# A change to a kernel

A Trainium2 kernel in Tile. Each change is traced through the code before it is run; then its result is given, and at the end why.

## The inputs

The reference program's inputs, by name, type and shape:

~~~text
L0_attn_X: float32 [2, 2048, 512]
L0_attn_ln_g: float32 [512]
L0_attn_ln_b: float32 [512]
L0_attn_Wq: float32 [512, 512]
L0_attn_bq: float32 [512]
L0_attn_Wk: float32 [512, 512]
L0_attn_bk: float32 [512]
L0_attn_Wv: float32 [512, 512]
L0_attn_bv: float32 [512]
L0_attn_Wo: float32 [512, 512]
L0_attn_bo: float32 [512]
L0_ffn_gate_up_packed: int32 [2816, 64]
L0_ffn_gate_up_scales: float16 [4, 2816]
L0_ffn_down_packed: int32 [512, 176]
L0_ffn_down_scales: float16 [11, 512]
~~~

## The kernel

This version passes the check below.

~~~python
import math
from contextlib import ExitStack
import concourse.bass as bass
import concourse.tile as tile
from concourse import mybir
from concourse.masks import make_identity
from concourse._compat import with_exitstack
F32 = mybir.dt.float32
F32R = mybir.dt.float32r
F16 = mybir.dt.float16
BF16 = mybir.dt.bfloat16
FP8 = mybir.dt.float8e4
I32 = mybir.dt.int32
AF = mybir.ActivationFunctionType
ALU = mybir.AluOpType
AX = mybir.AxisListType
PSUM = bass.MemoryType.PSUM
DRAM = bass.MemoryType.DRAM
P = 128
D = 512
TB = 512
NB, S = 2, 2048
NT = NB * S
NBLK = NT // TB
NH, DH = 16, 32
NHG = 4
I = 1408
NIT = I // P
NOT = 2 * NIT
NG = D // P
LN_EPS = 1e-5
RMS_EPS = 1e-6
NEG = -1e30
@with_exitstack
def macaron(ctx, tc, x, ln_g, ln_b, Wq, bq, Wk, bk, Wv, bv, Wo, bo,
            gu_packed, gu_scales, dn_packed, dn_scales, out):
    nc = tc.nc
    xf = x.rearrange("b s d -> (b s) d")
    outf = out.rearrange("b s d -> (b s) d")
    const = ctx.enter_context(tc.tile_pool(name="const", bufs=1))
    dram = ctx.enter_context(tc.tile_pool(name="dram", bufs=1, space=DRAM))
    wgu = ctx.enter_context(tc.tile_pool(name="wgu", bufs=1))
    x1_d = dram.tile([NT, D], F32, name="x1_d")
    wd_d = dram.tile([2, P, NIT, D], F32, name="wd_d")
    q_d = dram.tile([NB, NH, 96, S], F32, name="q_d")
    k_d = dram.tile([NB, NH, 96, S], F32, name="k_d")
    v_d = dram.tile([NT, D], F32, name="v_d")
    av_d = dram.tile([2, D, NT], F32, name="av_d")
    ident = const.tile([P, P], F32, name="ident")
    make_identity(nc, ident)
    ident_h = const.tile([P, P], F16, name="ident_h")
    make_identity(nc, ident_h)
    ident_b = const.tile([P, P], BF16, name="ident_b")
    make_identity(nc, ident_b)
    ones32 = const.tile([P, DH], F32, name="ones32")
    nc.vector.memset(ones32, 1.0)
    mhalf = const.tile([P, 4], F32, name="mhalf")
    nc.vector.memset(mhalf, -0.5)
    mask_qk = const.tile([P, P], BF16, name="mask_qk")
    mask_kq = const.tile([P, P], BF16, name="mask_kq")
    zeros_b = const.tile([P, P], BF16, name="zeros_b")
    nc.vector.memset(zeros_b, 0.0)
    nc.gpsimd.affine_select(out=mask_qk, in_=zeros_b, pattern=[[-1, P]], base=0,
                            channel_multiplier=1, compare_op=ALU.is_ge, fill=NEG)
    nc.gpsimd.affine_select(out=mask_kq, in_=zeros_b, pattern=[[1, P]], base=0,
                            channel_multiplier=-1, compare_op=ALU.is_ge, fill=NEG)
    v_gu = wgu.tile([P, NG, 2 * I], F32R, name="v_gu")
    s_gu = const.tile([P, NOT, NG], F32, name="s_gu")
    s_dn = const.tile([P, 4, NIT], F32, name="s_dn")
    def unpack(pool, W, nt, ng, nm):
        by = pool.tile([P, nt, ng, 2, 16], I32, name=f"by{nm}")
        t1 = pool.tile([P, nt, ng, 16], I32, name=f"t1{nm}")
        t2 = pool.tile([P, nt, ng, 16], I32, name=f"t2{nm}")
        w4 = W.rearrange("p t (g w) -> p t g w", w=16)
        shl, shr, band, bor = (ALU.logical_shift_left, ALU.logical_shift_right,
                               ALU.bitwise_and, ALU.bitwise_or)
        ts_ = nc.vector.tensor_scalar
        ts_(t1, w4, 0x08080808, 4, band, shl)
        ts_(t2, w4, 0x07070707, 2, band, shl)
        for t in range(nt):
            nc.vector.tensor_tensor(by[:, t, :, 0, :], t1[:, t], t2[:, t], bor)
        ts_(t1, w4, 2, 0x1C1C1C1C, shr, band)
        ts_(t2, w4, -0x7F7F7F80, None, band)
        for t in range(nt):
            nc.vector.tensor_tensor(by[:, t, :, 1, :], t1[:, t], t2[:, t], bor)
        return by.rearrange("p t g h w -> p (t g h w)").bitcast(FP8).rearrange(
            "p (t g c) -> p t g c", t=nt, g=ng)
    def load_wdown(wdp):
        wh = wdp.tile([P, NIT, D], F32R, name="wd_hi")
        wl = wdp.tile([P, NIT, D], F32R, name="wd_lo")
        return wh, wl
    def dequant(wd_hi, wd_lo):
        with tc.tile_pool(name="dq", bufs=1) as dq, \
                tc.tile_pool(name="dqd", bufs=4) as dqd, \
                tc.tile_pool(name="dqp", bufs=6, space=PSUM) as dqp, \
                tc.tile_pool(name="dqs", bufs=2, space=PSUM) as dqs:
            W = dq.tile([P, NOT, 64], I32, name="W")
            src = gu_packed.rearrange("(t b h) w -> h b t w", b=64, h=2)
            for h in range(2):
                nc.sync.dma_start(out=W[64 * h:64 * h + 64], in_=src[h])
            sc = dq.tile([NG, 2 * I], F16, name="sc")
            nc.sync.dma_start(out=sc, in_=gu_scales)
            Wd = dq.tile([P, 4, 16 * NIT], I32, name="Wd")
            nc.sync.dma_start(out=Wd, in_=dn_packed.rearrange("(t p) w -> p t w", p=P))
            scd = dq.tile([NIT, D], F16, name="scd")
            nc.sync.dma_start(out=scd, in_=dn_scales)
            scp = dq.tile([NG, NOT, 2, 64], F16, name="scp")
            nc.vector.tensor_copy(scp, sc.rearrange("g (t b h) -> g t h b", b=64, h=2))
            pss = dqs.tile([P, NOT, NG], F16, name="pss", tag="pss")
            for t in range(NOT):
                nc.tensor.transpose(pss[:, t, :], scp[:, t].rearrange("g h b -> g (h b)"),
                                    ident_h[:NG, :NG])
            nc.vector.tensor_copy(s_gu, pss)
            psd = dqs.tile([P, 4, 12], F16, name="psd", tag="pss")
            for t in range(4):
                nc.tensor.transpose(psd[:, t, :NIT], scd[:, t * P:(t + 1) * P],
                                    ident_h[:NIT, :NIT])
            nc.vector.tensor_copy(s_dn, psd[:, :, :NIT])
            by = unpack(dq, W, NOT, NG, "g")
            for t0 in range(0, NOT, 4):
                n = min(4, NOT - t0)
                for g in range(NG):
                    pt = dqp.tile([P, 512], F32, name="pt", tag="pt")
                    for t in range(n):
                        nc.tensor.matmul(out=pt[:, t * P:(t + 1) * P], lhsT=by[:, t0 + t, g, :],
                                         rhs=ident_h, start=True, stop=True)
                    dst = v_gu[:, g, t0 * P:(t0 + n) * P]
                    if g % 2:
                        nc.vector.tensor_scalar(dst, pt[:, :n * P], 64.0, None, ALU.mult)
                    else:
                        nc.scalar.activation(dst, pt[:, :n * P], AF.Copy, scale=64.0)
            byd = unpack(dq, Wd, 4, NIT, "d")
            for it in range(NIT):
                pt = dqp.tile([P, 512], F32, name="pt", tag="pt")
                for t in range(4):
                    dg = dqd.tile([P, P], F16, name="dg", tag="dg")
                    nc.vector.tensor_scalar(dg, ident_h, s_dn[:, t, it:it + 1], None, ALU.mult)
                    nc.tensor.matmul(out=pt[:, t * P:(t + 1) * P], lhsT=byd[:, t, it, :],
                                     rhs=dg, start=True, stop=True)
                nc.scalar.activation(wd_hi[:, it, :], pt, AF.Copy, scale=64.0)
                nc.vector.scalar_tensor_tensor(wd_lo[:, it, :], in0=pt, scalar=64.0,
                                               in1=wd_hi[:, it, :].bitcast(F32),
                                               op0=ALU.mult, op1=ALU.subtract)
    prev = {}
    nosync = mybir.DependencyInfo(mybir.DependencyClass.NoSync, mybir.DependencyReason.DATA)
    def pin(eng, bi):
        if eng in prev:
            tc.add_manual_dep(bi.ins, prev[eng].name, nosync, reason="order")
        prev[eng] = bi.ins
    def mm(ps, lhsT, rhs, start, stop):
        pin('pe', nc.tensor.matmul(out=ps, lhsT=lhsT, rhs=rhs, start=start, stop=stop))
    def tr(ps, src, idn):
        pin('pe', nc.tensor.transpose(ps, src, idn))
    def ln_scale(wk, xs, double):
        st = wk.tile([P, 6], F32, name="st", tag="st", bufs=4)
        nc.vector.bn_stats(st, xs)
        mv = wk.tile([P, 2], F32, name="mv", tag="mv", bufs=4)
        nc.vector.bn_aggr(mv, st)
        var = mv[:, 1:2]
        ve = wk.tile([P, 1], F32, name="ve", tag="ve", bufs=4)
        nc.vector.tensor_scalar(ve, var, LN_EPS, None, ALU.add)
        r1 = wk.tile([P, 1], F32, name="r1", tag="r1", bufs=4)
        nc.gpsimd.tensor_tensor(r1, ve, mhalf[:, 0:1], ALU.pow)
        if not double:
            return mv, r1
        v2 = wk.tile([P, 1], F32, name="v2", tag="v2", bufs=4)
        nc.vector.tensor_tensor(v2, r1, r1, ALU.mult)
        nc.vector.tensor_scalar(v2, v2, var, LN_EPS, ALU.mult, ALU.add)
        r2 = wk.tile([P, 1], F32, name="r2", tag="r2", bufs=4)
        nc.gpsimd.tensor_tensor(r2, v2, mhalf[:, 0:1], ALU.pow)
        nc.vector.tensor_tensor(r2, r2, r1, ALU.mult)
        return mv, r2
    def prep(wk, pp, xt, res, double=False, gT=None, bT=None, before=None):
        hi = wk.tile([P, NG, TB], F32R, name="xhi", tag="xhi")
        lo = wk.tile([P, NG, TB], F32R, name="xlo", tag="xlo")
        res += [hi, lo]
        xns = []
        def trans(s):
            xn, c = xns[s], slice(s * P, (s + 1) * P)
            pt = pp.tile([P, NG, P], F32, name="pt", tag="mm")
            for g in range(NG):
                tr(pt[:, g, :], xn[:, g * P:(g + 1) * P], ident)
                if g < NG - 1:
                    yield
            src = pt
            if double:
                src = wk.tile([P, NG, P], F32, name="xf", tag="xf")
                for g in range(NG):
                    nc.vector.tensor_scalar(src[:, g, :], pt[:, g, :], gT[:, g:g + 1],
                                            bT[:, g:g + 1], ALU.mult, ALU.add)
            nc.scalar.activation(hi[:, :, c], src, AF.Copy)
            eng = nc.gpsimd if double else nc.vector
            eng.tensor_tensor(lo[:, :, c], src, hi[:, :, c].bitcast(F32), ALU.subtract)
            yield
        for s in range(5):
            if s >= 4:
                yield from trans(s - 1)
                continue
            if before is not None:
                yield from before(s)
            mv, r = ln_scale(wk, xt[s], double)
            xn = wk.tile([P, D], F32, name="xn", tag="xn", bufs=2)
            if double:
                dst, srcv = xn, xt[s]
            else:
                dst = xn.rearrange("p (g h b) -> p g h b", g=NG, h=2)
                srcv = xt[s].rearrange("p (g b h) -> p g h b", g=NG, h=2)
            nc.vector.tensor_scalar(dst, srcv, mv[:, 0:1], r, ALU.subtract, ALU.mult)
            xns.append(xn)
            if s >= 1:
                yield from trans(s - 1)
    def filler(gen, total, slots, start=0):
        state = [gen, -start, 0]
        def step(all_=False):
            state[1] += 1
            while state[0] is not None and (all_ or state[2] * (slots - start) < total * state[1]):
                state[2] += 1
                try:
                    next(state[0])
                except StopIteration:
                    state[0] = None
        return step
    def blk(t, b, s):
        return t[b * TB + s * P:b * TB + (s + 1) * P, :]
    def load_x(wk, src, b):
        xt = []
        for s in range(4):
            xt.append(wk.tile([P, D], F32, name="xt", tag="xt", bufs=8))
            nc.sync.dma_start(out=xt[s], in_=blk(src, b, s))
        return xt
    LAG = 2
    DN_SPLIT = (2, 1, 2, 1, 2, 1, 2, 1)
    def ffn_stream(wk, pp, pd, wd_hi, wd_lo, blocks, first, dst, fill):
        pend = []
        def down(b, it, hh, hl, xt, dn):
            for s in range(4):
                c = slice(s * P, (s + 1) * P)
                if it == 0:
                    dn.append(pd.tile([P, D], F32, name=f"dn{s}", tag=f"dn{s}"))
                mm(dn[s], hh[:, c], wd_hi[:, it, :], it == 0, False)
                yield
                mm(dn[s], hh[:, c], wd_lo[:, it, :], False, False)
                yield
                mm(dn[s], hl[:, c], wd_hi[:, it, :], False, it == NIT - 1)
                if it == NIT - 1:
                    y = wk.tile([P, D], F32, name="y", tag="y", bufs=2)
                    nc.scalar.activation(y, dn[s], AF.Copy)
                    ss = wk.tile([P, 1], F32, name="ss", tag="ss", bufs=4)
                    sq = wk.tile([P, D], F32, name="sq", tag="sl")
                    nc.scalar.activation(sq, y, AF.Square, accum_out=ss)
                    nc.vector.tensor_scalar(ss, ss, 4.0 / D, 4.0 * RMS_EPS, ALU.mult, ALU.add)
                    rr = wk.tile([P, 1], F32, name="rr", tag="rr", bufs=4)
                    nc.gpsimd.tensor_tensor(rr, ss, mhalf[:, 0:1], ALU.pow)
                    nc.vector.scalar_tensor_tensor(xt[s], in0=y, scalar=rr, in1=xt[s],
                                                   op0=ALU.mult, op1=ALU.add)
                    nc.sync.dma_start(out=blk(dst, b, s), in_=xt[s])
                yield
        def advance(n):
            for _ in range(n):
                if next(pend[0], 1) == 1:
                    pend.pop(0)
                    return
        cur = first
        for b in blocks:
            xt, hi, lo = cur
            step, nxt = fill(b)
            dn = []
            for it in range(NIT):
                acc = []
                drain = len(pend) >= LAG
                for part in range(2):
                    ot = it + part * NIT
                    a = wk.tile([P, TB], F32, name=f"a{part}", tag=f"a{part}")
                    for g in range(NG):
                        pg = pp.tile([P, TB], F32, name="pg", tag="mm")
                        w = v_gu[:, g, ot * P:(ot + 1) * P]
                        mm(pg, w, hi[:, g, :], True, False)
                        mm(pg, w, lo[:, g, :], False, True)
                        sg = s_gu[:, ot, g:g + 1]
                        if g == 0:
                            nc.scalar.activation(a, pg, AF.Copy, scale=sg)
                        else:
                            nc.vector.scalar_tensor_tensor(a, in0=pg, scalar=sg, in1=a,
                                                           op0=ALU.mult, op1=ALU.add)
                        if drain:
                            advance(DN_SPLIT[4 * part + g])
                        step()
                    acc.append(a)
                    if part == 0:
                        sl = wk.tile([P, TB], F32, name="sl", tag="sl")
                        nc.scalar.activation(sl, a, AF.Silu)
                if drain:
                    assert next(pend[0], 1) == 1
                    pend.pop(0)
                h = wk.tile([P, TB], F32, name="h", tag="h", bufs=1)
                nc.gpsimd.tensor_tensor(h, sl, acc[1], ALU.mult)
                hh = wk.tile([P, TB], F32R, name="hh", tag="hh", bufs=3)
                nc.scalar.activation(hh, h, AF.Copy)
                hl = wk.tile([P, TB], F32R, name="hl", tag="hl", bufs=3)
                nc.gpsimd.tensor_tensor(hl, h, hh.bitcast(F32), ALU.subtract)
                pend.append(down(b, it, hh, hl, xt, dn))
            step(True)
            cur = nxt
        for g in pend:
            for _ in g:
                pass
        return cur
    def run_all(gen):
        for _ in gen:
            pass
    WB = 2 * 3 * NG * D
    with tc.tile_pool(name="wbig", bufs=1) as wbp:
        wd_t = wbp.tile([P, WB], F32R, name="wd_t", tag="w")
        wd_hi = wd_t[:, :NIT * D].rearrange("p (i d) -> p i d", d=D)
        wd_lo = wd_t[:, NIT * D:2 * NIT * D].rearrange("p (i d) -> p i d", d=D)
        dequant(wd_hi, wd_lo)
        nc.sync.dma_start(out=wd_d[0], in_=wd_hi.bitcast(F32))
        nc.sync.dma_start(out=wd_d[1], in_=wd_lo.bitcast(F32))
        with tc.tile_pool(name="wk1", bufs=2) as wk, tc.tile_pool(name="wq", bufs=1) as wqp, \
                tc.tile_pool(name="pp1", bufs=4, space=PSUM) as pp, \
                tc.tile_pool(name="pd1", bufs=1, space=PSUM) as pd:
            gT = wqp.tile([P, NG], F32, name="gT")
            bT = wqp.tile([P, NG], F32, name="bT")
            bqT = wqp.tile([P, NG], F32, name="bqT")
            bkT = wqp.tile([P, NG], F32, name="bkT")
            bvb = wqp.tile([P, D], F32, name="bvb")
            def fill1(b):
                if b < NBLK - 1:
                    nxt = [load_x(wk, xf, b + 1)]
                    return filler(prep(wk, pp, nxt[0], nxt), 16, 84, 40), nxt
                nxt = [load_x(wk, x1_d, 0)]
                return filler(prep(wk, pp, nxt[0], nxt, True, gT, bT), 16, 84, 40), nxt
            cur = [load_x(wk, xf, 0)]
            for t, src in ((gT, ln_g), (bT, ln_b), (bqT, bq), (bkT, bk)):
                nc.sync.dma_start(out=t, in_=src.rearrange("(g p) -> p g", p=P))
            nc.sync.dma_start(out=bvb, in_=bv.rearrange("(o d) -> o d", o=1).broadcast_to([P, D]))
            run_all(prep(wk, pp, cur[0], cur))
            cur = ffn_stream(wk, pp, pd, wd_hi, wd_lo, range(NBLK), cur, x1_d, fill1)
            wq_t = wbp.tile([P, WB], F32R, name="wq_t", tag="w")
            ws = []
            for i, W in enumerate((Wq, Wk, Wv)):
                wf = wk.tile([P, NG, D], F32, name="wf", tag="wf", bufs=1)
                nc.sync.dma_start(out=wf, in_=W.rearrange("(g p) d -> p g d", p=P))
                wh, wl = (wq_t[:, (2 * i + k) * NG * D:(2 * i + k + 1) * NG * D]
                          .rearrange("p (g d) -> p g d", d=D) for k in range(2))
                nc.scalar.activation(wh, wf, AF.Copy)
                nc.vector.tensor_tensor(wl, wf, wh.bitcast(F32), ALU.subtract)
                ws.append((wh, wl))
            for b in range(NBLK):
                xt, hi, lo = cur
                nxt = []
                step = lambda all_=False: None
                if b + 1 < NBLK:
                    nxt = [load_x(wk, x1_d, b + 1)]
                    step = filler(prep(wk, pp, nxt[0], nxt, True, gT, bT), 16, 130)
                bb, t0 = b // (S // TB), (b % (S // TB)) * TB
                def three(ps, L, R):
                    k = 0
                    for x_, y_ in ((0, 0), (0, 1), (1, 0)):
                        for g in range(NG):
                            mm(ps, L[x_](g), R[y_](g), k == 0, k == 3 * NG - 1)
                            k += 1
                            step()
                for w, (wt, bias) in enumerate(((ws[0], bqT), (ws[1], bkT))):
                    for f in range(4):
                        ps = pp.tile([P, TB], F32, name="ps", tag="mm")
                        three(ps, [lambda g, W=W: W[:, g, f * P:(f + 1) * P] for W in wt],
                              [lambda g, X=X: X[:, g, :] for X in (hi, lo)])
                        qh = wk.tile([P, TB], F32R, name="qh", tag="hh", bufs=3)
                        ql = wk.tile([P, TB], F32R, name="ql", tag="hl", bufs=3)
                        nc.scalar.activation(qh, ps, AF.Identity, bias=bias[:, f:f + 1])
                        nc.vector.scalar_tensor_tensor(ql, in0=ps, scalar=bias[:, f:f + 1],
                                                       in1=qh.bitcast(F32), op0=ALU.add,
                                                       op1=ALU.subtract)
                        dst = (q_d, k_d)[w][bb, 4 * f:4 * f + 4, :, t0:t0 + TB]
                        rows = ((qh, 0), (ql, 1), (qh, 2)) if w == 0 else \
                            ((qh, 0), (qh, 1), (ql, 2))
                        for srct, r in rows:
                            nc.sync.dma_start(out=dst[:, 32 * r:32 * r + 32, :],
                                              in_=srct.bitcast(F32))
                for s in range(4):
                    ps = pp.tile([P, TB], F32, name="ps", tag="mm")
                    three(ps, [lambda g, X=X: X[:, g, s * P:(s + 1) * P] for X in (hi, lo)],
                          [lambda g, W=W: W[:, g, :] for W in ws[2]])
                    vt = wk.tile([P, D], F32, name="vt", tag="a0")
                    nc.vector.tensor_tensor(vt, ps, bvb, ALU.add)
                    nc.sync.dma_start(out=v_d[b * TB + s * P:b * TB + (s + 1) * P, :], in_=vt)
                step(True)
                cur = nxt
    NJ = S // TB
    scale = 1.0 / math.sqrt(DH)
    with tc.tile_pool(name="kp", bufs=6) as kp, tc.tile_pool(name="qp", bufs=4) as qp, \
            tc.tile_pool(name="vp", bufs=3) as vp, tc.tile_pool(name="pt", bufs=6) as ptp, \
            tc.tile_pool(name="ac", bufs=1) as acp, tc.tile_pool(name="wk3", bufs=1) as wk, \
            tc.tile_pool(name="psA", bufs=3, space=PSUM) as psA, \
            tc.tile_pool(name="psB", bufs=3, space=PSUM) as psB, \
            tc.tile_pool(name="psC", bufs=1, space=PSUM) as psC:
        onesr = acp.tile([2, TB], F32R, name="onesr")
        onesf = acp.tile([2, TB], F32, name="onesf")
        nc.vector.memset(onesf, 1.0)
        nc.vector.tensor_copy(onesr, onesf)
        steps = [(b, hg, j) for b in range(NB) for hg in range(NHG) for j in range(NJ)]
        ktiles, vtiles, qtiles = {}, {}, {}
        def load_qk(b, hg, j):
            kt = kp.tile([98, 4, TB], F32R, name="kt", tag="kt")
            nc.sync.dma_start(out=kt[0:96].bitcast(F32),
                              in_=k_d[b, 4 * hg:4 * hg + 4, :, j * TB:(j + 1) * TB]
                              .rearrange("h r t -> r h t"))
            for h in range(4):
                nc.sync.dma_start(out=kt[96:98, h, :].bitcast(F32), in_=onesr.bitcast(F32))
            ktiles[b, hg, j] = kt
            qt = qp.tile([98, 4, TB], F32R, name="qt", tag="qt")
            nc.sync.dma_start(out=qt[0:96].bitcast(F32),
                              in_=q_d[b, 4 * hg:4 * hg + 4, :, j * TB:(j + 1) * TB]
                              .rearrange("h r t -> r h t"))
            qtiles[b, hg, j] = qt
        def load_v(b, hg, i):
            vt = vp.tile([P, 8, P], F32, name="vt", tag="vt")
            nc.sync.dma_start(
                out=vt, in_=v_d[b * S + i * 8 * P:b * S + (i + 1) * 8 * P, hg * P:(hg + 1) * P]
                .rearrange("(k p) d -> p k d", p=P))
            vtiles[b, hg, i] = vt
        def pass_a():
            todo = []
            for i, (b, hg, j) in enumerate(steps):
                if i == 0:
                    load_qk(*steps[0])
                if i + 1 < len(steps):
                    load_qk(*steps[i + 1])
                qt = qtiles[b, hg, j]
                mx = wk.tile([P, 16, NJ], F32, name="mx", tag="mx", bufs=2)
                for h in range(4):
                    for qs in range(4):
                        lq = qt[0:96, h, qs * P:(qs + 1) * P]
                        for c in range(j + 1):
                            pa = psA.tile([P, TB], F32, name="pa", tag="pa")
                            kt = ktiles[b, hg, c]
                            if c < j:
                                w = TB
                                mm(pa, lq, kt[0:96, h, :], True, True)
                            else:
                                w = (qs + 1) * P
                                m = max(w, 256)
                                mm(pa[:, :m], lq, kt[0:96, h, :m], True, False)
                                mm(pa[:, w - P:w], ident_b, mask_qk, False, True)
                            pin('dve', nc.vector.tensor_reduce(mx[:, 4 * h + qs, c:c + 1],
                                                               pa[:, :w], AX.X, ALU.max))
                            if todo and next(todo[0], 1) == 1:
                                todo.pop(0)
                            yield w
                todo.append(put_max(qt, mx, j + 1))
            for g in todo:
                run_all(g)
        def put_max(qt, mx, nch):
            yield
            m = mx[:, :, 0]
            if nch > 1:
                m = wk.tile([P, 16], F32, name="m", tag="m", bufs=2)
                pin('dve', nc.vector.tensor_reduce(m, mx[:, :, :nch], AX.X, ALU.max))
            yield
            yield
            pm = psB.tile([P, TB], F32, name="pm", tag="st")
            tr(pm[0:16, 0:P], m, ident)
            mh = wk.tile([16, P], F32R, name="mh", tag="mh", bufs=2)
            ml = wk.tile([16, P], F32R, name="ml", tag="ml", bufs=2)
            pin('act', nc.scalar.activation(mh, pm[0:16, 0:P], AF.Copy, scale=-1.0))
            pin('dve', nc.vector.scalar_tensor_tensor(
                ml, in0=pm[0:16, 0:P], scalar=-1.0, in1=mh.bitcast(F32), op0=ALU.mult,
                op1=ALU.subtract))
            for r, t in ((96, mh), (97, ml)):
                nc.sync.dma_start(out=qt[r:r + 1].bitcast(F32)
                                  .rearrange("o h (s q) -> o (h s) q", q=P),
                                  in_=t.bitcast(F32))
        def den_mm(den, src, c, start, stop):
            for h in range(4):
                mm(den[h * 32:(h + 1) * 32, c:], ones32, src[:, h, c:], start, stop)
        ON_POOL = {4: (0, 1, 2, 3), 8: (0, 1, 3, 4, 6), 12: (0, 1, 3, 4, 6, 7, 9, 10),
                   16: (0, 1, 3, 4, 6, 7, 9, 10, 12, 13)}
        def pass_b():
            units = [(s, k) for s in steps for k in range(4 * (s[2] + 1))]
            state = {}
            def scores(s, k, h):
                b, hg, j = s
                r = k - 4 * j
                q0 = P * max(r, 0)
                c0 = min(q0, TB - 256)
                kt, qt = ktiles[b, hg, k // 4], qtiles[s]
                if h == 0:
                    state[s, k] = ptp.tile([P, 4, TB], F32, name="p", tag="p"), q0
                p = state[s, k][0]
                st = psB.tile([P, TB], F32, name="st", tag="st")
                mm(st[:, c0:], kt[:, h, (k % 4) * P:(k % 4 + 1) * P], qt[:, h, c0:], True, r < 0)
                if r >= 0:
                    mm(st[:, q0:q0 + P], ident_b, mask_kq, False, True)
                pin('act', nc.scalar.activation(p[:, h, q0:], st[:, q0:], AF.Exp, scale=scale))
                return TB - q0
            def finish(s, avs, den, acc):
                b, hg, j = s
                new = den is None
                if new:
                    den = psC.tile([P, TB], F32, name="den", tag="den")
                den_mm(den, acc, 0, new, True)
                rec = wk.tile([P, TB], F32, name="rec", tag="rec", bufs=2)
                pin('act', nc.scalar.activation(rec, den, AF.Copy))
                yield
                for c in range(0, TB, P):
                    pin('dve', nc.vector.reciprocal(rec[:, c:c + P], rec[:, c:c + P]))
                    yield
                pin('pool', nc.gpsimd.tensor_tensor(avs, avs, rec, ALU.mult))
                yield
                yield
                ah = wk.tile([P, TB], F32R, name="ah", tag="ah")
                al = wk.tile([P, TB], F32R, name="al", tag="al")
                pin('act', nc.scalar.activation(ah, avs, AF.Copy))
                yield
                pin('pool', nc.gpsimd.tensor_tensor(al, avs, ah.bitcast(F32), ALU.subtract))
                for i, t in enumerate((ah, al)):
                    nc.sync.dma_start(out=av_d[i, hg * P:(hg + 1) * P,
                                               b * S + j * TB:b * S + (j + 1) * TB],
                                      in_=t.bitcast(F32))
            for h in range(4):
                scores(*units[0], h)
            av = den = acc = None
            late = []
            for i, (s, k) in enumerate(units):
                b, hg, j = s
                n = 4 * (j + 1)
                if i + 1 < len(units):
                    for h in range(2):
                        yield scores(*units[i + 1], h)
                if k == 0:
                    if j == 0:
                        load_v(b, hg, 0)
                        load_v(b, hg, 1)
                    av = psC.tile([P, TB], F32, name="av", tag="av")
                    den, acc, nden = None, None, 0
                p, q0 = state.pop((s, k))
                v = vtiles[b, hg, k // 8]
                for h in range(4):
                    mm(av[h * 32:(h + 1) * 32, q0:], v[:, k % 8, h * 32:(h + 1) * 32],
                       p[:, h, q0:], k == 0, k == n - 1)
                if k == 1 and late:
                    next(late[-1])
                for _ in range(len(late) if k > 1 else len(late) - 1):
                    if late and next(late[0], 1) == 1:
                        late.pop(0)
                if k == 0:
                    acc = p
                elif k in ON_POOL[n]:
                    pin('pool', nc.gpsimd.tensor_tensor(acc[:, :, q0:], acc[:, :, q0:],
                                                        p[:, :, q0:], ALU.add))
                else:
                    if nden == 0:
                        den = psC.tile([P, TB], F32, name="den", tag="den")
                    den_mm(den, p, q0, nden == 0, False)
                    nden += 1
                if k == n - 1:
                    avs = wk.tile([P, TB], F32, name="avs", tag="avs", bufs=3)
                    pin('act', nc.scalar.activation(avs, av, AF.Copy))
                    late.append(finish(s, avs, den, acc))
                yield 0
                if i + 1 < len(units):
                    for h in range(2, 4):
                        yield scores(*units[i + 1], h)
            for g in late:
                run_all(g)
        LEAD = 18 * 4 * TB
        ga, gb = pass_a(), pass_b()
        pa_ = pb_ = 0
        while ga is not None or gb is not None:
            if gb is None or (ga is not None and pa_ < pb_ + LEAD):
                w = next(ga, None)
                if w is None:
                    ga = None
                else:
                    pa_ += w
            else:
                w = next(gb, None)
                if w is None:
                    gb = None
                else:
                    pb_ += w
    with tc.tile_pool(name="wd4", bufs=1) as wdp, tc.tile_pool(name="wk4", bufs=2) as wk, \
            tc.tile_pool(name="pp4", bufs=4, space=PSUM) as pp, \
            tc.tile_pool(name="pd4", bufs=1, space=PSUM) as pd:
        bob = wdp.tile([P, D], F32, name="bob")
        nc.sync.dma_start(out=bob, in_=bo.rearrange("(o d) -> o d", o=1).broadcast_to([P, D]))
        wf = wk.tile([P, NG, D], F32, name="wof", tag="at0", bufs=1)
        nc.sync.dma_start(out=wf, in_=Wo.rearrange("(g p) d -> p g d", p=P))
        wo = [wdp.tile([P, NG, D], F32R, name=f"wo{i}") for i in range(2)]
        nc.scalar.activation(wo[0], wf, AF.Copy)
        nc.vector.tensor_tensor(wo[1], wf, wo[0].bitcast(F32), ALU.subtract)
        def load4(b):
            xt = load_x(wk, x1_d, b)
            at = [wk.tile([P, NG, TB], F32R, name=f"at{i}", tag=f"at{i}", bufs=1)
                  for i in range(2)]
            for i in range(2):
                nc.sync.dma_start(out=at[i].bitcast(F32),
                                  in_=av_d[i, :, b * TB:(b + 1) * TB]
                                  .rearrange("(g p) t -> p g t", p=P))
            def oproj(s):
                nc.gpsimd.tensor_tensor(xt[s], xt[s], bob, ALU.add)
                ps = pp.tile([P, D], F32, name="ps", tag="mm")
                k = 0
                for a, w in ((0, 0), (0, 1), (1, 0)):
                    for g in range(NG):
                        mm(ps, at[a][:, g, s * P:(s + 1) * P], wo[w][:, g, :], k == 0, k == 11)
                        k += 1
                        if k < 12:
                            yield
                nc.vector.tensor_tensor(xt[s], xt[s], ps, ALU.add)
                yield
            return xt, oproj
        def prep4(b):
            xt, oproj = load4(b)
            nxt = [xt]
            return prep(wk, pp, xt, nxt, before=oproj), nxt
        g0, cur = prep4(0)
        wd_hi = wdp.tile([P, NIT, D], F32R, name="wd_hi")
        wd_lo = wdp.tile([P, NIT, D], F32R, name="wd_lo")
        for it in range(NIT):
            nc.sync.dma_start(out=wd_hi[:, it, :].bitcast(F32), in_=wd_d[0, :, it, :])
            nc.sync.dma_start(out=wd_lo[:, it, :].bitcast(F32), in_=wd_d[1, :, it, :])
        run_all(g0)
        def fill4(b):
            if b + 1 < NBLK:
                g, nxt = prep4(b + 1)
                return filler(g, 64, 84, 24), nxt
            return (lambda all_=False: None), None
        ffn_stream(wk, pp, pd, wd_hi, wd_lo, range(NBLK), cur, outf, fill4)
_INS = ['L0_attn_X', 'L0_attn_ln_g', 'L0_attn_ln_b', 'L0_attn_Wq', 'L0_attn_bq', 'L0_attn_Wk',
        'L0_attn_bk', 'L0_attn_Wv', 'L0_attn_bv', 'L0_attn_Wo', 'L0_attn_bo',
        'L0_ffn_gate_up_packed', 'L0_ffn_gate_up_scales', 'L0_ffn_down_packed',
        'L0_ffn_down_scales']
_OUTS = [((2, 2048, 512), 'float32')]
def kernel(**inputs):
    import numpy as _np
    import concourse.bacc as _bacc
    import concourse.tile as _tile
    from concourse import mybir as _mybir
    from concourse.bass_utils import run_bass_kernel_spmd as _run
    nc = _bacc.Bacc("TRN2", target_bir_lowering=False, num_devices=1)
    arrays, args = {}, []
    for name in _INS:
        a = _np.ascontiguousarray(inputs[name])
        arrays[f"in_{name}_dram"] = a
        args.append(nc.dram_tensor(f"in_{name}_dram", a.shape, _mybir.dt.from_np(a.dtype), kind="ExternalInput").ap())
    for i, (shape, dtype) in enumerate(_OUTS):
        dt = _mybir.dt.from_np(_np.dtype(dtype))
        args.append(nc.dram_tensor(f"out_{i}_dram", shape, dt, kind="ExternalOutput").ap())
    with _tile.TileContext(nc) as tc:
        macaron(tc, *args)
    r = _run(nc, [arrays], core_ids=[0])
    got = tuple(r.results[0][f"out_{i}_dram"] for i in range(len(_OUTS)))
    return got[0]
~~~

## The check

Each version is built for the chip and then run in the instruction-level simulator with its race detector on. The run must end, and the outputs must be finite and agree with the reference within bounds. A version can fail by a data race, a semaphore race, a deadlock, NaN or inf, wrong values, a read of memory that it has not written, or a refusal by the build. The simulator fills memory that was never written with NaN and refuses most reads of bytes that still belong to an earlier tile. Tile gives a tile its slot at its first write; tiles of one tag take their slots in the order in which the code first writes them, while other ready work may be reordered; a deadlock over slots is found when the kernel is built.

## Change 1, to the kernel above

~~~diff
--- before.py
+++ after.py
@@ -1,5 +1,6 @@
 import math
 from contextlib import ExitStack
+from itertools import accumulate
 import concourse.bass as bass
 import concourse.tile as tile
 from concourse import mybir
@@ -45,25 +46,24 @@
     q_d = dram.tile([NB, NH, 96, S], F32, name="q_d")
     k_d = dram.tile([NB, NH, 96, S], F32, name="k_d")
     v_d = dram.tile([NT, D], F32, name="v_d")
+    rec_d = dram.tile([NB * NHG * (S // TB), 4, TB], F32, name="rec_d")
     av_d = dram.tile([2, D, NT], F32, name="av_d")
     ident = const.tile([P, P], F32, name="ident")
     make_identity(nc, ident)
     ident_h = const.tile([P, P], F16, name="ident_h")
     make_identity(nc, ident_h)
-    ident_b = const.tile([P, P], BF16, name="ident_b")
-    make_identity(nc, ident_b)
     ones32 = const.tile([P, DH], F32, name="ones32")
     nc.vector.memset(ones32, 1.0)
     mhalf = const.tile([P, 4], F32, name="mhalf")
     nc.vector.memset(mhalf, -0.5)
-    mask_qk = const.tile([P, P], BF16, name="mask_qk")
-    mask_kq = const.tile([P, P], BF16, name="mask_kq")
-    zeros_b = const.tile([P, P], BF16, name="zeros_b")
-    nc.vector.memset(zeros_b, 0.0)
-    nc.gpsimd.affine_select(out=mask_qk, in_=zeros_b, pattern=[[-1, P]], base=0,
-                            channel_multiplier=1, compare_op=ALU.is_ge, fill=NEG)
-    nc.gpsimd.affine_select(out=mask_kq, in_=zeros_b, pattern=[[1, P]], base=0,
-                            channel_multiplier=-1, compare_op=ALU.is_ge, fill=NEG)
+    mask_qk = const.tile([P, TB], BF16, name="mask_qk")
+    nc.vector.memset(mask_qk, 0.0)
+    nc.gpsimd.affine_select(out=mask_qk[:, TB - P:], in_=mask_qk[:, TB - P:], pattern=[[-1, P]],
+                            base=0, channel_multiplier=1, compare_op=ALU.is_ge, fill=NEG)
+    cap_kq = const.tile([P, P], F32, name="cap_kq")
+    nc.vector.memset(cap_kq, -NEG)
+    nc.gpsimd.affine_select(out=cap_kq, in_=cap_kq, pattern=[[1, P]], base=0,
+                            channel_multiplier=-1, compare_op=ALU.is_ge, fill=0.0)
     v_gu = wgu.tile([P, NG, 2 * I], F32R, name="v_gu")
     s_gu = const.tile([P, NOT, NG], F32, name="s_gu")
     s_dn = const.tile([P, 4, NIT], F32, name="s_dn")
@@ -396,9 +396,7 @@
             tc.tile_pool(name="psB", bufs=3, space=PSUM) as psB, \
             tc.tile_pool(name="psC", bufs=1, space=PSUM) as psC:
         onesr = acp.tile([2, TB], F32R, name="onesr")
-        onesf = acp.tile([2, TB], F32, name="onesf")
-        nc.vector.memset(onesf, 1.0)
-        nc.vector.tensor_copy(onesr, onesf)
+        nc.vector.memset(onesr.bitcast(F32), 1.0)
         steps = [(b, hg, j) for b in range(NB) for hg in range(NHG) for j in range(NJ)]
         ktiles, vtiles, qtiles = {}, {}, {}
         def load_qk(b, hg, j):
@@ -420,8 +418,22 @@
                 out=vt, in_=v_d[b * S + i * 8 * P:b * S + (i + 1) * 8 * P, hg * P:(hg + 1) * P]
                 .rearrange("(k p) d -> p k d", p=P))
             vtiles[b, hg, i] = vt
+        at = dict(pe=0.0, dve=0.0, act=0.0, pool=0.0)
+        free = dict(pa=[0.0] * 3, st=[0.0] * 3)
+        mode = [0]
+        def spend(eng, cost, ready=0.0):
+            at[eng] = max(at[eng], ready) + cost
+            return at[eng]
+        def pe_spend(cost, ready=0.0, tiled=False):
+            if mode[0] and not tiled:
+                cost += 87
+            mode[0] = tiled
+            return spend('pe', cost, ready)
+        def ring(name, t):
+            free[name] = free[name][1:] + [t]
         def pass_a():
             todo = []
+            cost = 0
             for i, (b, hg, j) in enumerate(steps):
                 if i == 0:
                     load_qk(*steps[0])
@@ -433,21 +445,24 @@
                     for qs in range(4):
                         lq = qt[0:96, h, qs * P:(qs + 1) * P]
                         for c in range(j + 1):
+                            w = TB if c < j else (qs + 1) * P
+                            m = max(w, 256)
+                            yield cost, free['pa'][0]
+                            cost = a_cost(w)
                             pa = psA.tile([P, TB], F32, name="pa", tag="pa")
-                            kt = ktiles[b, hg, c]
+                            mm(pa[:, :m], lq, ktiles[b, hg, c][0:96, h, :m], True, True)
+                            t = pe_spend(m / 2.4 + 3, free['pa'][0])
+                            ring('pa', spend('dve', cost, t + 200) + 60)
+                            mo = mx[:, 4 * h + qs, c:c + 1]
                             if c < j:
-                                w = TB
-                                mm(pa, lq, kt[0:96, h, :], True, True)
+                                pin('dve', nc.vector.tensor_reduce(mo, pa, AX.X, ALU.max))
                             else:
-                                w = (qs + 1) * P
-                                m = max(w, 256)
-                                mm(pa[:, :m], lq, kt[0:96, h, :m], True, False)
-                                mm(pa[:, w - P:w], ident_b, mask_qk, False, True)
-                            pin('dve', nc.vector.tensor_reduce(mx[:, 4 * h + qs, c:c + 1],
-                                                               pa[:, :w], AX.X, ALU.max))
+                                pin('dve', nc.vector.tensor_tensor_reduce(
+                                    out=pa[:, :w], in0=pa[:, :w], in1=mask_qk[:, TB - w:],
+                                    scale=1.0, scalar=2 * NEG, op0=ALU.add, op1=ALU.max,
+                                    accum_out=mo))
                             if todo and next(todo[0], 1) == 1:
                                 todo.pop(0)
-                            yield w
                 todo.append(put_max(qt, mx, j + 1))
             for g in todo:
                 run_all(g)
@@ -457,16 +472,21 @@
             if nch > 1:
                 m = wk.tile([P, 16], F32, name="m", tag="m", bufs=2)
                 pin('dve', nc.vector.tensor_reduce(m, mx[:, :, :nch], AX.X, ALU.max))
+            for _ in range(4):
+                yield
+            pm = psB.tile([P, TB], F32, name="pm", tag="st")
+            tr(pm[0:16, 0:P], m, ident)
+            ring('st', pe_spend(110, free['st'][0]) + 420)
+            mf = wk.tile([16, P], F32, name="mf", tag="mf", bufs=2)
+            pin('act', nc.scalar.activation(mf, pm[0:16, 0:P], AF.Copy, scale=-1.0))
+            mh = wk.tile([16, P], F32R, name="mh", tag="mh", bufs=2)
+            ml = wk.tile([16, P], F32R, name="ml", tag="ml", bufs=2)
+            pin('act', nc.scalar.activation(mh, mf, AF.Copy))
+            spend('act', 320, at['pe'] + 200)
             yield
             yield
-            pm = psB.tile([P, TB], F32, name="pm", tag="st")
-            tr(pm[0:16, 0:P], m, ident)
-            mh = wk.tile([16, P], F32R, name="mh", tag="mh", bufs=2)
-            ml = wk.tile([16, P], F32R, name="ml", tag="ml", bufs=2)
-            pin('act', nc.scalar.activation(mh, pm[0:16, 0:P], AF.Copy, scale=-1.0))
-            pin('dve', nc.vector.scalar_tensor_tensor(
-                ml, in0=pm[0:16, 0:P], scalar=-1.0, in1=mh.bitcast(F32), op0=ALU.mult,
-                op1=ALU.subtract))
+            pin('dve', nc.vector.tensor_tensor(ml, mf, mh.bitcast(F32), ALU.subtract))
+            spend('dve', 150)
             for r, t in ((96, mh), (97, ml)):
                 nc.sync.dma_start(out=qt[r:r + 1].bitcast(F32)
                                   .rearrange("o h (s q) -> o (h s) q", q=P),
@@ -474,11 +494,17 @@
         def den_mm(den, src, c, start, stop):
             for h in range(4):
                 mm(den[h * 32:(h + 1) * 32, c:], ones32, src[:, h, c:], start, stop)
-        ON_POOL = {4: (0, 1, 2, 3), 8: (0, 1, 3, 4, 6), 12: (0, 1, 3, 4, 6, 7, 9, 10),
-                   16: (0, 1, 3, 4, 6, 7, 9, 10, 12, 13)}
+            pe_spend((TB - c) / 0.6 + 60, 0, True)
+        ON_POOL = {4: (0, 1, 2, 3), 8: (0, 1, 3, 4, 6), 12: (0, 1, 3, 4, 6, 7, 9, 10), 16: (0, 1, 3, 4, 6, 7, 9, 10, 12, 13)}
+        MARGIN = 0.14
+        AHEAD = 2
+        RAMP = 0.2
+        SLACK = 0.03
+        def on_pool(s):
+            return range(0, 4 * NJ, 2) if s == steps[-1] else ON_POOL[4 * s[2] + 4]
         def pass_b():
             units = [(s, k) for s in steps for k in range(4 * (s[2] + 1))]
-            state = {}
+            state, done = {}, {}
             def scores(s, k, h):
                 b, hg, j = s
                 r = k - 4 * j
@@ -489,22 +515,41 @@
                     state[s, k] = ptp.tile([P, 4, TB], F32, name="p", tag="p"), q0
                 p = state[s, k][0]
                 st = psB.tile([P, TB], F32, name="st", tag="st")
-                mm(st[:, c0:], kt[:, h, (k % 4) * P:(k % 4 + 1) * P], qt[:, h, c0:], True, r < 0)
-                if r >= 0:
-                    mm(st[:, q0:q0 + P], ident_b, mask_kq, False, True)
+                mm(st[:, c0:], kt[:, h, (k % 4) * P:(k % 4 + 1) * P], qt[:, h, c0:], True, True)
+                t = pe_spend((TB - c0) / 2.4 + 3, free['st'][0])
+                t = spend('act', (TB - q0) * 0.833 + 52, t + 200)
+                ring('st', t + 60)
+                done[s, k] = t
                 pin('act', nc.scalar.activation(p[:, h, q0:], st[:, q0:], AF.Exp, scale=scale))
-                return TB - q0
+            def cap(s, k, h):
+                q0 = P * (k - 4 * s[2])
+                if q0 >= 0:
+                    done[s, k] = spend('dve', 335, done[s, k] + 200)
+                    d = state[s, k][0][:, h:h + 2, q0:q0 + P]
+                    pin('dve', nc.vector.tensor_tensor(
+                        d, d, cap_kq.rearrange("p (o q) -> p o q", o=1).broadcast_to([P, 2, P]),
+                        ALU.min))
             def finish(s, avs, den, acc):
                 b, hg, j = s
                 new = den is None
                 if new:
                     den = psC.tile([P, TB], F32, name="den", tag="den")
                 den_mm(den, acc, 0, new, True)
-                rec = wk.tile([P, TB], F32, name="rec", tag="rec", bufs=2)
-                pin('act', nc.scalar.activation(rec, den, AF.Copy))
-                yield
-                for c in range(0, TB, P):
-                    pin('dve', nc.vector.reciprocal(rec[:, c:c + P], rec[:, c:c + P]))
+                dens = wk.tile([P, TB], F32, name="dens", tag="dens")
+                pin('act', nc.scalar.activation(dens, den, AF.Copy))
+                r16 = wk.tile([P, 16], F32, name="r16", tag="r16", bufs=2)
+                nc.sync.dma_start(out=r16, in_=dens.rearrange("(h r) t -> h r t", r=32)[:, 0, :]
+                                  .rearrange("h (c i) -> h c i", i=16))
+                yield
+                yield
+                pin('dve', nc.vector.reciprocal(r16, r16))
+                rd = rec_d[(b * NHG + hg) * NJ + j]
+                nc.sync.dma_start(out=rd.rearrange("h (c i) -> (h c) i", i=16), in_=r16)
+                rec = wk.tile([P, TB], F32, name="rec", tag="rec")
+                for h in range(4):
+                    nc.sync.dma_start(out=rec[32 * h:32 * h + 32, :],
+                                      in_=rd[h:h + 1, :].broadcast_to([32, TB]))
+                for _ in range(4):
                     yield
                 pin('pool', nc.gpsimd.tensor_tensor(avs, avs, rec, ALU.mult))
                 yield
@@ -518,68 +563,115 @@
                     nc.sync.dma_start(out=av_d[i, hg * P:(hg + 1) * P,
                                                b * S + j * TB:b * S + (j + 1) * TB],
                                       in_=t.bitcast(F32))
-            for h in range(4):
-                scores(*units[0], h)
+            for i in range(AHEAD):
+                for h in range(4):
+                    yield 0, free['st'][0]
+                    scores(*units[i], h)
             av = den = acc = None
-            late = []
+            late, direct = [], []
             for i, (s, k) in enumerate(units):
                 b, hg, j = s
                 n = 4 * (j + 1)
-                if i + 1 < len(units):
-                    for h in range(2):
-                        yield scores(*units[i + 1], h)
+                cost = pv_cost(k, n)
+                nxt = units[i + AHEAD] if i + AHEAD < len(units) else None
+                if nxt:
+                    cost += st_cost(nxt[1], 4 * nxt[0][2] + 4)
+                if i == 0:
+                    cap(*units[0], 0)
+                    cap(*units[0], 2)
+                for h in range(2):
+                    yield cost / 4, free['st'][0]
+                    if nxt:
+                        scores(*nxt, h)
+                    if h == 1 and i + 1 < len(units):
+                        cap(*units[i + 1], 0)
+                if i == 0 or (j == NJ - 1 and k == 8 and i + 8 < len(units)):
+                    nb, nhg, _ = units[min(i, 1) * (i + 8)][0]
+                    load_v(nb, nhg, 0)
+                    load_v(nb, nhg, 1)
                 if k == 0:
-                    if j == 0:
-                        load_v(b, hg, 0)
-                        load_v(b, hg, 1)
                     av = psC.tile([P, TB], F32, name="av", tag="av")
-                    den, acc, nden = None, None, 0
+                    den, acc = None, None
                 p, q0 = state.pop((s, k))
+                ready = done.pop((s, k)) + 60
+                yield 0, ready
                 v = vtiles[b, hg, k // 8]
                 for h in range(4):
                     mm(av[h * 32:(h + 1) * 32, q0:], v[:, k % 8, h * 32:(h + 1) * 32],
                        p[:, h, q0:], k == 0, k == n - 1)
+                pe_spend((TB - q0) / 0.6 + 60, ready, True)
                 if k == 1 and late:
                     next(late[-1])
                 for _ in range(len(late) if k > 1 else len(late) - 1):
                     if late and next(late[0], 1) == 1:
                         late.pop(0)
+                while direct:
+                    den_mm(*direct.pop())
                 if k == 0:
                     acc = p
-                elif k in ON_POOL[n]:
-                    pin('pool', nc.gpsimd.tensor_tensor(acc[:, :, q0:], acc[:, :, q0:],
-                                                        p[:, :, q0:], ALU.add))
-                else:
-                    if nden == 0:
+                elif k not in on_pool(s):
+                    if den is None:
                         den = psC.tile([P, TB], F32, name="den", tag="den")
-                    den_mm(den, p, q0, nden == 0, False)
-                    nden += 1
+                        new = True
+                    direct.append((den, p, q0, new, False))
+                    new = False
                 if k == n - 1:
                     avs = wk.tile([P, TB], F32, name="avs", tag="avs", bufs=3)
                     pin('act', nc.scalar.activation(avs, av, AF.Copy))
+                    spend('act', 478, at['pe'] + 200)
+                for h in range(2, 4):
+                    yield cost / 4, free['st'][0]
+                    if nxt:
+                        scores(*nxt, h)
+                    if h == 2 and i + 1 < len(units):
+                        cap(*units[i + 1], 2)
+                if k and k in on_pool(s):
+                    spend('pool', 105 + 8.5 * (TB - q0), at['pe'])
+                    pin('pool', nc.gpsimd.tensor_tensor(acc[:, :, q0:], acc[:, :, q0:],
+                                                        p[:, :, q0:], ALU.add))
+                if k == n - 1:
                     late.append(finish(s, avs, den, acc))
-                yield 0
-                if i + 1 < len(units):
-                    for h in range(2, 4):
-                        yield scores(*units[i + 1], h)
             for g in late:
                 run_all(g)
-        LEAD = 18 * 4 * TB
+        def a_cost(w):
+            return 65 + w * 1.04
+        def st_cost(k, n):
+            return 4 * max(min(TB, P * (n - k)), 256) / 2.4
+        def pv_cost(k, n):
+            return 87 + min(TB, P * (n - k)) / 0.6 * (1 if k in (0, *ON_POOL[n]) else 2)
+        def share(costs):
+            t = list(accumulate(costs, initial=0))
+            return [x / t[-1] for x in t], t[-1]
+        fa, ta = share(sum(4 * a_cost(P * (qs + 1)) + 4 * j * a_cost(TB) for qs in range(4))
+                       for j in range(NJ))
+        fb, tb = share(sum(st_cost(k, n) + pv_cost(k, n) for k in range(n))
+                       for n in range(4, 4 * NJ + 4, 4))
+        lead = max(fa[j + 1] - fb[j] for j in range(NJ)) + MARGIN
+        def target(x):
+            if x >= fb[NJ - 1]:
+                return x + lead
+            j = max(j for j in range(NJ - 1) if fb[j] <= x)
+            y = [fa[j + 1] + RAMP, fa[j + 2] + RAMP]
+            return min(y[0] + (y[1] - y[0]) * (x - fb[j]) / (fb[j + 1] - fb[j]), x + lead)
         ga, gb = pass_a(), pass_b()
+        ra, rb = next(ga), next(gb)
         pa_ = pb_ = 0
-        while ga is not None or gb is not None:
-            if gb is None or (ga is not None and pa_ < pb_ + LEAD):
-                w = next(ga, None)
-                if w is None:
-                    ga = None
+        while ra or rb:
+            if not (ra and rb):
+                first = bool(ra)
+            else:
+                gap = pa_ / ta - target(pb_ / tb)
+                ea, eb = max(ra[1], at['pe']), max(rb[1], at['pe'])
+                if gap < -SLACK or gap > SLACK or abs(ea - eb) < 1:
+                    first = gap < 0
                 else:
-                    pa_ += w
+                    first = ea < eb
+            if first:
+                ra = next(ga, None)
+                pa_ += ra[0] if ra else 0
             else:
-                w = next(gb, None)
-                if w is None:
-                    gb = None
-                else:
-                    pb_ += w
+                rb = next(gb, None)
+                pb_ += rb[0] if rb else 0
     with tc.tile_pool(name="wd4", bufs=1) as wdp, tc.tile_pool(name="wk4", bufs=2) as wk, \
             tc.tile_pool(name="pp4", bufs=4, space=PSUM) as pp, \
             tc.tile_pool(name="pd4", bufs=1, space=PSUM) as pd:
~~~

### Trace

1. Hunks in order.
 - Imports: `accumulate` is added.
 - Constants: `rec_d` (DRAM [32,4,512]) is added. `ident_b`, `mask_kq` and `zeros_b` go, `mask_qk` widens to [P,512] BF16, and `cap_kq` [P,P] F32 is added.
 - `onesr`: a direct memset through a bitcast.
 - Cost model: Python numbers only (`at`, `free`, `mode`).
 - `pass_a`: the mask moves from a matmul into `tensor_tensor_reduce` on PSUM tag `pa`.
 - `put_max`: `mf` is added, with more yields.
 - `scores`/`cap`: the causal mask becomes a `min` on `p` after Exp.
 - `finish`: `dens`, `r16`, a DRAM round trip and `rec` with one buffer.
 - `pass_b`: `AHEAD = 2`, a deferred list `direct`, Pool adds moved later, `load_v` earlier, `on_pool(s)` special for the last step.
 - Scheduler: share and target fractions replace `LEAD`.

2. Masks. `mask_qk[:, TB - w:]` has width w, and its last 128 columns hold the triangle q - k >= 0, else NEG. For qs=0, w=128 is the triangle alone; for qs=3, w=512 is 384 zeros and then the triangle. The matmul covers m = max(w,256) columns, so the reduce reads written bytes. Only one input of the reduce is in PSUM and its output is fp32, which is legal. `cap_kq` keeps 1e30 where q >= k and puts 0 elsewhere; min(exp, 0) = 0. A masked score reaches inf only if it exceeds the row maximum by about 500 before scaling, and the min clears even that. The masks are sound.

3. Is every diagonal tile capped before it is read? Scores for units 0 and 1 come first. Unit 0 calls `cap(*units[0], 0)` and 2; unit i then caps unit i+1 for heads 0-1 and 2-3, before PV of i+1. The scores of i+1 were emitted in unit i-1 (or in the preamble). In a middle step with j=1, k=4 gives q0=0 and k=7 gives q0=384; the slice is 128 wide and lies inside the written `q0:`. Closed by the `cap(*units[i + 1], ...)` pair.

4. Space. Phase 4: `v_gu` 45056; wd4 = 2048 + 16384 + 45056 = 63488; wk4 = xhi, xlo, xt 49152, then xn, y, sl, a0, a1 20480, h 2048, hh, hl 12288, at0, at1 16384, so 100352; small tiles about 768 when padded to 32 bytes. Constants: 512 + 256 + 128 + 32 + 1024 + 512 + 352 + 192 = 3008. The total is 212672 against about 208 KiB (about 212,800), so it fits by little more than 100 bytes. Phase 3: 45056 + 49152 + 32768 + 12288 + 49152 + 2048 + about 18200 + 3008 = about 211.7 thousand, which also fits. PSUM stays at 3+3+2 banks.

5. Reciprocal route. `dens` rows 0, 32, 64, 96 are read through dim 0 with a step of 32 partitions, [4,32,16] into `r16` [128,16]. Element order agrees: partition h*32+c. The two shapes differ in rank with equal counts; the Trainium skill does not say how a builder matches them. `rd` viewed as `(h c) i` takes it back in the same order, and each head's row is broadcast to 32 partitions. A DMA reading what an earlier one wrote needs its completion wait; the tracked `rec_d` tile supplies it.

6. Slots of `p` (6). At k=1 the new p(i+2), p(i+1), p(i), the current acc and the previous acc are held: five. At k=0: new, i+1, i, previous acc, and the deferred p(i-1): five. Later: new, i+1, i, acc, deferred: five. No cycle appears. `vt` (3): at j=3, k=8 the first half's last PV was at k=7, so the second half plus two new tiles make three.

7. Lead. By hand fb is about [0, .07, .26, .57, 1], fa about [0, .08, .27, .58, 1], lead about .57. At B=0 A must reach about .28, so `put_max` of step 0 has run. Before B starts j=3 (x about .555) A is near 1.1, and the eight or so nexts of `put_max` lie within the 16 trips of the next j=0. `kt(hg+1,2)` is requested with B late in j=2; it waits for scores k<=3 of j=3, which do not depend on DMAs issued behind it: the `rec` loads of the pending finish precede it. No deadlock is shown.

8. Denominator. Before the change `den_mm(den, p, q0, ...)` ran in the same unit. Now `direct.append((den, p, q0, new, False))` in unit i, and `while direct: den_mm(*direct.pop())` earlier in the body of unit i+1. For n=8, direct units are k=2, 5, 7; k=7 is drained in the next step's k=0, and `finish` starts its `den_mm` at k=1. The order holds, and `den`'s start flag travels with the first entry. For n=12, k=11 drains the same way; for n=16 in a middle group, k=14 drains at k=15 and k=15 at the next k=0.

9. What drains the very last entry? For `steps[-1]`, `on_pool` gives range(0, 16, 2) = 0, 2, ..., 14. k=15 is not in it, so after its PV and after its `while direct` (which drains only nothing newer than k=14) unit 15 appends an entry. The loop ends. The next lines are `for g in late: run_all(g)`, and `finish` does `den_mm(den, acc, 0, new, True)` only. No line empties `direct` after the loop. The last entry is dropped.

10. Effect. The step is b=1, hg=3, j=3; k=15 has q0=384. PV did accumulate `p` of k=15 into `av`, but `den` lacks it for queries 1920 to 2047 in four heads. For query 2047 the numerator uses 2048 keys and the denominator 1920, so with even weights the ratio is 6% too large; on average about 3%. `den` is written in full by the k=1 entry, so nothing is NaN or unwritten, and no race arises. The output rows of those 128 tokens pass through Wo, the residual and the second FFN. The hi/lo splits throughout the kernel suggest bounds far tighter than an error of this size, though the bounds are not printed.

11. Weighing. Masks, caps, slots, space and the DRAM round trip close on the printed lines, apart from the rank of the `r16` copy. The certain fault on every schedule is the undrained `direct` entry of the final unit, giving finite but wrong attention for 128 tokens. The forecast is a failure by wrong values; the remaining doubt is whether the bounds are loose enough to hide it.

Verdict before the run: it gives wrong values (chance of passing: 23 in 100).

### Result

The version produced NaN or inf.

~~~text
NonfiniteError: dt.float32@st_12294_set:[[512, 128], [1, 512]]_acted has 2 nonfinite elements, 0.0030517578125%
~~~

## Trying a fix

The message names the activated form of `st`, all 128 by 512 of it: 2 of 65536 elements is the printed 0.0030517578125%. The `Exp` in `scores` reads that whole tile when `q0` is 0. The change removed the `mask_kq` matmul before it, so future keys reach `Exp` unmasked, although the subtracted maximum covers allowed keys only. With `scale` 1/sqrt(32), an excess above about 502 overflows fp32; likely two such scores of the diagonal block did. Step 2 saw this but trusted the later `min`, which comes after the checked inf. A repair must bound diagonal scores before `Exp`; 400 gives about e^70.7, and `cap` still zeroes future keys. The separate loss found in step 9 needs `direct` emptied before the last `finish`.

~~~diff
--- before.py
+++ after.py
@@ -521,4 +521,7 @@
                 ring('st', t + 60)
                 done[s, k] = t
+                if r >= 0:
+                    pin('dve', nc.vector.tensor_scalar(st[:, q0:q0 + P], st[:, q0:q0 + P],
+                                                       400.0, None, ALU.min))
                 pin('act', nc.scalar.activation(p[:, h, q0:], st[:, q0:], AF.Exp, scale=scale))
             def cap(s, k, h):
@@ -632,4 +635,6 @@
                 if k == n - 1:
                     late.append(finish(s, avs, den, acc))
+            while direct:
+                den_mm(*direct.pop())
             for g in late:
                 run_all(g)
~~~

Only the 128 diagonal columns hold future keys, and each is now bounded before `Exp`; allowed scores lie near or below zero and stay unchanged. The drain adds the missing k=15 term before the closing matmul. No tile or slot is added, and the clamp follows its matmul in program order, so the new `dve` edge closes no cycle. What remains is a wrong row maximum, which would overflow outside the diagonal, or another hidden fault. Chance of passing: 82 in 100.

The patched version passed the check.

The pass bears out the cause: the drain after the loop cannot change what an `Exp` reads, so it was the clamp that removed the inf. Whether the check needed the drain as well is not shown, and the patched version was not run on a chip. The clamp bounds the diagonal scores that `Exp` reads and keeps `cap`, at the price of one more DVE operation per diagonal tile, which `spend` leaves uncounted. "Only the 128 diagonal columns hold future keys" is false: at k - 4j = 3, columns 256 to 383 do too, but `Exp` skips them.

## Why change 1 failed

The check decides: NaN or inf in an activation's result (`_acted` in the message) fails, even in an intermediate. Before the change the matmul of `ident_b` and `mask_kq` added about -1e30 to the future keys' scores in PSUM ahead of `AF.Exp`, so a score of the size that overflowed here could not do so. By the code's arithmetic min(inf, 0) is 0, so this inf would be erased before PV; on that reading only the checker objects, and no chip run exists.

The trace in hindsight. Step 2 met the cause in a sentence that the code bears out: "A masked score reaches inf only if it exceeds the row maximum by about 500 before scaling, and the min clears even that." It then closed it wrongly with "The masks are sound." That assumed that only the value after `min` counts, while the check lists NaN or inf as a failure of its own. Whether the inputs reach such scores was not printed before the run, but nothing printed excluded it.

Steps 8 to 10 found a real second fault in the code: the last `direct` entry, k = 15 of `steps[-1]`, is never drained. The patched version drains it after the loop. Its effect alone was not run, since the inf stopped the first run and the try mended both. Step 10's figure is slightly low: 2048/1920 is 6.7% too large, not 6%. Step 11 wrongly counted the masks as closed, and so forecast wrong values where the inf came first.

To carry over. When a mask moves from before Exp to after it, check whether the subtracted maximum covers the masked entries too. If it does not, the Exp output can overflow and fail a check on intermediates even though a later min erases it.
